# A change to a kernel

A Trainium2 kernel in raw Bass. Each change is traced through the code before it is run; then its result is given, and at the end why.

## The inputs

The reference program's inputs, by name, type and shape:

~~~text
x: float32 [12500, 128]
src: int32 [212500]
dst: int32 [212500]
edge_weight: float32 [212500]
L0_gnn_W1: float32 [128, 64]
L0_gnn_a_src1: float32 [64]
L0_gnn_a_dst1: float32 [64]
L0_gnn_b1: float32 [64]
L0_gnn_W2: float32 [64, 128]
L0_gnn_a_src2: float32 [128]
L0_gnn_a_dst2: float32 [128]
L0_gnn_b2: float32 [128]
L1_gnn_Wq: float32 [128, 128]
L1_gnn_bq: float32 [128]
L1_gnn_Wk: float32 [128, 128]
L1_gnn_bk: float32 [128]
L1_gnn_Wv: float32 [128, 128]
L1_gnn_bv: float32 [128]
L1_gnn_Wskip: float32 [128, 128]
L1_gnn_bskip: float32 [128]
L1_gnn_Wo: float32 [128, 128]
L1_gnn_bo: float32 [128]
L1_gnn_g1: float32 [128]
L1_gnn_b1: float32 [128]
L1_gnn_Wf1: float32 [128, 512]
L1_gnn_bf1: float32 [512]
L1_gnn_Wf2: float32 [512, 128]
L1_gnn_bf2: float32 [128]
L1_gnn_g2: float32 [128]
L1_gnn_b2: float32 [128]
L2_gnn_Wm: float32 [257, 128]
L2_gnn_bm: float32 [128]
L2_gnn_W1: float32 [256, 128]
L2_gnn_b1: float32 [128]
L2_gnn_W2: float32 [128, 128]
L2_gnn_b2: float32 [128]
~~~

## The kernel

This version passes the check below. Parts that the changes do not touch are left out, as marked.

~~~python
import concourse.bass as bass
from concourse import mybir
from contextlib import ExitStack
P = 128
G = 16
GE = G * P
SLOTS = 3
QUAD = 4
QUADS = G // QUAD
NT = 125
BANK = 512
BIG = 1e30
C_IN = 128
HID = 64
ROW1 = HID + 2
HEADS = 8
HD = C_IN // HEADS
FF = 512
EPS_LN = 1e-5
EPS_SM = 1e-16
# ... lines 21 to 42 left out
def build(nc, t, out):
# ... lines 44 to 46 left out
    ds = bass.ds
    N = t["x"].shape[0]
# ... lines 49 to 51 left out
    NW = N + P
    assert NG >= 2 * SLOTS
    _, CONST = constants()
# ... lines 55 to 71 left out
    def dram(name, shape, dt=fp32):
        return nc.dram_tensor(name, shape, dt, kind="Internal").ap()
    def sbuf(ctx, name, shape, dt=fp32):
        return ctx.enter_context(nc.sbuf_tensor(f"{name}_{ctx.number}", list(shape), dt))
    def psum(ctx, name, shape):
        return ctx.enter_context(nc.psum_tensor(f"{name}_{ctx.number}", list(shape), fp32))
    def sem(ctx, name):
        ctx.semaphores.append(nc.alloc_semaphore(f"{name}_{ctx.number}"))
        return ctx.semaphores[-1]
    def wait(eng, semaphore, value):
        if not isinstance(value, int) or value > 0:
            eng.wait_ge(semaphore, value)
    def wait_apart(eng, semaphore, value, past):
        if not isinstance(value, int):
            value = eng.to_reg(value)
        eng.wait_ge(*past)
        wait(eng, semaphore, value)
    def spread(ap, *dims):
        return bass.AP(ap.tensor, ap.offset, [list(ap.ap[0]), *[list(d) for d in dims]])
    def over_partitions(ap, n):
        return bass.AP(ap.tensor, ap.offset, [[0, n], *[list(d) for d in ap.ap]])
# ... lines 93 to 111 left out
        def turn(self, i):
            self.i, self.at = i, 0
# ... lines 114 to 123 left out
        def link(self, instruction, apart=False):
            self.note(instruction)
            self.settle(apart)
# ... lines 127 to 137 left out
    x1 = dram("x1", (N, C_IN))
    x2 = dram("x2", (N, C_IN))
    x3 = dram("x3", (N, C_IN))
    h1_T = dram("h1_T", (C_IN, N))
    q_rows = dram("q_rows", (NW, C_IN))
    kv_rows = dram("kv_rows", (N, 2 * C_IN))
# ... lines 144 to 146 left out
    PIECES = 2
    BLOCK = -(-N // (PIECES * G))
# ... lines 149 to 151 left out
    acc = sbuf(whole, "acc", [P, 2, NW])
# ... lines 153 to 155 left out
    ident, iota, ones = const("ident"), const("iota"), const("ones")
    def turns_of(S):
        assert N % (NT * S) == 0
        return N // (NT * S)
    def halves_of(S):
        return range(0, (S + 1) // 2), range((S + 1) // 2, S)
    def parts_loop(eng, turns, part):
        def turn(i):
            part((i, 0), None if isinstance(i, int) and i == 0 else (i - 1, 1))
            part((i, 1), (i, 0))
# ... lines 166 to 171 left out
    def parts_ahead_loop(eng, turns, part):
        def turn(i):
            last = isinstance(i, int) and i == turns - 1
            part((i, 1), (i, 0), None if isinstance(i, int) and i == 0 else (i - 1, 1))
            part(None if last else (i + 1, 0), (i, 1), (i, 0))
# ... lines 177 to 183 left out
    def node_rows(table, b):
        return table[ds(b * NT, NT), :]
    class Norm:
# ... lines 187 to 191 left out
        def statistics(self, chain, x):
            chain.link(nc.vector.bn_stats(self.stats[:], x), apart=True)
            return nc.vector.bn_aggr(self.mean_var[:], self.stats[:])
        def root(self, eps):
            return nc.scalar.activation(self.std[:], self.mean_var[:, 1:2], ACT.Sqrt, bias=eps)
        def scale(self, chain, y, x):
            chain.link(nc.vector.reciprocal(self.rstd[:], self.std[:]))
            return nc.vector.tensor_scalar(y, x, self.mean_var[:, 0:1], self.rstd[:], ALU.subtract, ALU.mult)
# ... lines 200 to 205 left out
    WIDE = 4
    TURN = WIDE * NT
    assert N % TURN == 0
    def turn_rows(table, i):
        return table[i * TURN:(i + 1) * TURN, :].rearrange("(p s) c -> p s c", s=WIDE)
    def of_tile(columns, s):
        return columns[:, s:TURN:WIDE]
    def prepare_and_first():
        TURNS = N // TURN
        TILES = NCH // P
        GROUPS = [range(a, min(a + WIDE, TILES)) for a in range(0, TILES, WIDE)]
# ... lines 217 to 220 left out
        with Phase() as ctx:
            W = dict(w=sbuf(ctx, "w", [C_IN, HID]), w_T=sbuf(ctx, "w_T", [HID, C_IN]), a=sbuf(ctx, "a", [HID, 2]),
                     to_dst=sbuf(ctx, "to_dst", [C_IN, P]), to_src=sbuf(ctx, "to_src", [C_IN, HID + 1]))
            eps = sbuf(ctx, "eps", [NT, 1])
# ... lines 225 to 230 left out
            h_T = [sbuf(ctx, f"h_T{n}", [C_IN, TURN]) for n in range(2)]
# ... lines 232 to 242 left out
            turned = [psum(ctx, f"turned{n}", [P, BANK]) for n in range(2)]
# ... lines 244 to 248 left out
            consts_in, weights_in, pads_set = (sem(ctx, n) for n in ("consts_in", "weights_in", "pads_set"))
            w_turned, w_T_copied, wa_ready, weights_ready = (
                sem(ctx, n) for n in ("w_turned", "w_T_copied", "wa_ready", "weights_ready"))
            x_in = [sem(ctx, f"x_in{n}") for n in range(3)]
            rows_stored = [sem(ctx, f"rows_stored{n}") for n in range(2)]
            stats_ready, var_ready, std_ready, rstd_ready, y_ready, h_T_turned, h_T_ready, products, rows_ready = (
# ... lines 255 to 257 left out
            steps, group_ready, unit_turned, unit_ready, edges_stored, rest_stored = (
                sem(ctx, n) for n in ("steps", "group_ready", "unit_turned", "unit_ready", "edges_stored", "rest_stored"))
# ... lines 260 to 264 left out
            with nc.Block() as block:
                @block.sync
                def _(sp):
# ... lines 268 to 271 left out
                    def load_x(i):
                        sp.dma_start(x[i % 3][:], turn_rows(t["x"], i)).then_inc(x_in[i % 3], 16)
# ... lines 274 to 276 left out
                        def load(to, ap):
                            loads_of[n] += 16
                            sp.dma_start(to, ap).then_inc(edges_in[n], 16)
# ... lines 280 to 320 left out
                def _(dve):
# ... lines 322 to 328 left out
                    def statistics(i):
# ... lines 330 to 337 left out
                    def scale(i):
# ... lines 339 to 347 left out
                    def link(instruction):
                        done[0] += 1
                        instruction.then_inc(steps, 1)
                        dve.wait_ge(steps, done[0])
# ... lines 352 to 367 left out
                    def unit_out(u):
                        n, part = UNITS[u]
                        a, b = GROUPS[n].start * P, GROUPS[n].stop * P
                        to = (idx_out, *loc_out)[part][:, a:b]
# ... lines 372 to 391 left out
                def _(act):
                    def root(i):
                        act.wait_ge(var_ready, i + 1)
                        nc.scalar.activation(std[i % 2][:], mean_var[i % 2][:, :, 1], ACT.Sqrt, bias=eps[:]).then_inc(std_ready, 1)
                    def relu(i):
                        act.wait_ge(h_T_turned, i + 1)
                        wait(act, products, i - 1)
                        nc.scalar.activation(h_T[i % 2][:], turned[i % 2][:, 0:TURN], ACT.Relu).then_inc(h_T_ready, 1)
# ... lines 400 to 412 left out
                    def store_unit(u):
                        n, part = UNITS[u]
                        cols = slice(GROUPS[n].start * P, GROUPS[n].stop * P)
# ... lines 416 to 430 left out
                def _(pe):
# ... lines 432 to 437 left out
                    def turn_y(i):
                        pe.wait_ge(y_ready, i + 1)
                        wait(pe, h_T_ready, i - 1)
                        for s in range(WIDE):
                            last = nc.tensor.transpose(of_tile(turned[i % 2], s), y[i % 2][:, s, :], ident[0:NT, 0:NT])
                        last.then_inc(h_T_turned, 1)
# ... lines 444 to 463 left out
    def nodes_second():
        S = 5
        TURNS = turns_of(S)
        HALVES = halves_of(S)
        with Phase() as ctx:
            W = gat_weights(ctx, t["L0_gnn_W2"], t["L0_gnn_a_src2"], t["L0_gnn_a_dst2"], HID, C_IN)
            bias = sbuf(ctx, "bias", [NT, HID])
            sums = [sbuf(ctx, f"sums{s}", [ROW1, NT]) for s in range(S)]
            rden = [sbuf(ctx, f"rden{s}", [NT, 1]) for s in range(S)]
            rows = [sbuf(ctx, f"rows{s}", [NT, ROW1]) for s in range(S)]
            h_T = [sbuf(ctx, f"h_T{s}", [HID, NT]) for s in range(S)]
            bank = [psum(ctx, f"bank{s}", [P, BANK]) for s in range(S)]
            node_ps = [bank[s][0:NT, 0:ROW1] for s in range(S)]
            h_T_ps = [bank[s][0:HID, ROW1:ROW1 + NT] for s in range(S)]
            dst_ps = [bank[s][:, ROW1 + NT:ROW1 + 2 * NT] for s in range(S)]
            src_ps = [bank[s][0:NT, ROW1 + 2 * NT:ROW1 + 2 * NT + 1] for s in range(S)]
            weights_in, w_turned, w_T_copied = (sem(ctx, n) for n in ("weights_in", "w_turned", "w_T_copied"))
            wa_ready, weights_ready = (sem(ctx, n) for n in ("wa_ready", "weights_ready"))
            steps = [[sem(ctx, f"steps{n}_{half}") for half in range(2)] for n in range(2)]
            stored = [sem(ctx, f"stored{s}") for s in range(S)]
            sums_ready, node_ready, h_ready, h_T_turned, h_T_ready, products, rows_ready = (
                sem(ctx, n) for n in ("sums_ready", "node_ready", "h_ready", "h_T_turned", "h_T_ready",
                                      "products", "rows_ready"))
            with nc.Block() as block:
                @block.sync
                def _(sp):
# ... lines 490 to 493 left out
                    def turn(i):
                        for s in range(S):
                            sp.wait_ge(rows_ready, i * S + s + 1)
                            sp.wait_ge(weights_in, 64)
                            sp.dma_start(node_rows(table1, i * S + s), rows[s][:]).then_inc(stored[s], 16)
                    turns_loop(sp, TURNS, turn)
                    for s in range(S):
                        sp.wait_ge(stored[s], 16 * TURNS)
                @block.vector
                def _(dve):
# ... lines 504 to 509 left out
                    nc.vector.tensor_copy(W["to_dst"][:], spread(W["wa_ps"][:, 1:2], [0, P])).then_inc(weights_ready, 1)
                    def normalise(i, half, chain):
                        for s in HALVES[half]:
                            dve.wait_ge(node_ready, i * S + s + 1)
                            wait(dve, stored[s], i * 16)
# ... lines 515 to 520 left out
                            nc.vector.tensor_scalar(h, h, 0.0, None, ALU.max).then_inc(h_ready, 1)
                    chains = [[Chain(dve, steps[n][half]) for half in range(2)] for n in range(2)]
                    def part(first, second):
                        if first:
                            one = chains[0][first[1]]
                            one.turn(first[0])
                            normalise(*first, one)
                    parts_loop(dve, TURNS, part)
                @block.scalar
                def _(act):
                    act.wait_ge(weights_ready, 1)
                    def copy_sums(i, half):
                        for s in HALVES[half]:
                            wait(act, node_ready, i * S - S + s + 1)
                            nc.scalar.activation(sums[s][:], acc[0:ROW1, 0, ds((i * S + s) * NT, NT)], ACT.Copy).then_inc(sums_ready, 1)
                    def copy_h(i, half):
                        for s in HALVES[half]:
                            act.wait_ge(h_T_turned, i * S + s + 1)
                            nc.scalar.activation(h_T[s][:], h_T_ps[s], ACT.Copy).then_inc(h_T_ready, 1)
                    def copy_products(i, half):
                        for s in HALVES[half]:
                            act.wait_ge(products, i * S + s + 1)
                            nc.scalar.activation(acc[:, 1, ds((i * S + s) * NT, NT)], dst_ps[s], ACT.Copy)
                            nc.scalar.activation(rows[s][:, HID:HID + 1], src_ps[s], ACT.Copy).then_inc(rows_ready, 1)
                    def part(first, second):
                        if first:
                            copy_sums(*first)
                        if second:
                            copy_h(*second)
                            copy_products(*second)
                    parts_loop(act, TURNS, part)
                @block.tensor
                def _(pe):
                    pe.wait_ge(weights_in, 64)
                    nc.tensor.transpose(W["w_T_ps"][:], W["w"][:], ident[0:HID, 0:HID]).then_inc(w_turned, 1)
                    pe.wait_ge(w_T_copied, 1)
                    nc.tensor.matmul(W["wa_ps"][:], W["w_T"][:], W["a"][:], start=True, stop=True).then_inc(wa_ready, 1)
                    pe.wait_ge(weights_ready, 1)
                    def turn_sums(i, half):
                        for s in HALVES[half]:
                            pe.wait_ge(sums_ready, i * S + s + 1)
                            wait(pe, rows_ready, i * S - S + s + 1)
                            nc.tensor.transpose(node_ps[s], sums[s][:], ident[0:ROW1, 0:ROW1]).then_inc(node_ready, 1)
                    def turn_h(i, half):
                        for s in HALVES[half]:
                            wait_apart(pe, h_ready, i * S + s + 1, (weights_ready, 1))
                            nc.tensor.transpose(h_T_ps[s], rows[s][:, 0:HID], ident[0:NT, 0:NT]).then_inc(h_T_turned, 1)
                    def multiply(i, half):
                        for s in HALVES[half]:
                            pe.wait_ge(h_T_ready, i * S + s + 1)
                            nc.tensor.matmul(src_ps[s], h_T[s][:], W["to_src"][:, 0:1],
                                             start=True, stop=True)
                            nc.tensor.matmul(dst_ps[s], W["to_dst"][:], h_T[s][:], start=True, stop=True).then_inc(products, 1)
# ... lines 574 to 580 left out
                    parts_loop(pe, TURNS, part)
    def by_feature(ap):
        return ap.rearrange("(f a) -> f a", a=1)
    def head_major_to_dim_major(ap):
        return spread(ap, [1, HD], [HD, HEADS])
    def load_by_dim(load, to, ap, n):
        for d in range(HD):
            load(to[d * HEADS:(d + 1) * HEADS, :], bass.AP(ap.tensor, ap.offset + d * n, [[HD * n, HEADS], [1, n]]))
    class Rows:
        def __init__(self, ctx, name, eps):
            buffers = lambda n, *shape: [sbuf(ctx, f"{name}_{n}{m}", list(shape)) for m in range(2)]
            self.eps = eps
            self.stats = buffers("stats", NT, WIDE, 6)
            self.mean_var = buffers("mean_var", NT, WIDE, 2)
            self.std, self.rstd, self.shift = (buffers(n, NT, WIDE) for n in ("std", "rstd", "shift"))
            self.stats_ready, self.var_ready, self.std_ready, self.rstd_ready, self.shift_ready = (
                sem(ctx, f"{name}_{n}") for n in ("stats_ready", "var_ready", "std_ready", "rstd_ready", "shift_ready"))
        def statistics(self, dve, n, rows):
            for s in range(WIDE):
                last = nc.vector.bn_stats(self.stats[n % 2][:, s, :], rows[:, s, :])
            last.then_inc(self.stats_ready, 1)
            dve.wait_ge(self.stats_ready, n + 1)
            for s in range(WIDE):
                last = nc.vector.bn_aggr(self.mean_var[n % 2][:, s, :], self.stats[n % 2][:, s, :])
            last.then_inc(self.var_ready, 1)
        def root(self, act, n):
            act.wait_ge(self.var_ready, n + 1)
            nc.scalar.activation(self.std[n % 2][:], self.mean_var[n % 2][:, :, 1], ACT.Sqrt, bias=self.eps[:]).then_inc(self.std_ready, 1)
        def factors(self, dve, n, shift=True):
            dve.wait_ge(self.std_ready, n + 1)
            nc.vector.reciprocal(self.rstd[n % 2][:], self.std[n % 2][:]).then_inc(self.rstd_ready, 1)
            dve.wait_ge(self.rstd_ready, n + 1)
            if shift:
                nc.vector.scalar_tensor_tensor(self.shift[n % 2][:], self.mean_var[n % 2][:, :, 0], -1.0, self.rstd[n % 2][:],
                                               ALU.mult, ALU.mult).then_inc(self.shift_ready, 1)
        def act_scale(self, act, n, to, rows, kind=ACT.Identity):
            act.wait_ge(self.shift_ready, n + 1)
            for s in range(WIDE):
                last = nc.scalar.activation(to[:, s, :], rows[:, s, :], kind,
# ... lines 620 to 630 stand in the diff
            b_qkv = sbuf(ctx, "b_qkv", [NT, QKV])
# ... lines 632 to 794 stand in the diff
        def __init__(self, ctx, heads, begun):
            self.heads, self.rows, self.begun = heads, heads * G, begun
            H, R = self.heads, self.rows
            self.start = [sbuf(ctx, f"start{n}", [R, P]) for n in range(SLOTS)]
            self.end = [sbuf(ctx, f"end{n}", [R, P]) for n in range(SLOTS)]
            self.one = [sbuf(ctx, f"one{n}", [H, G]) for n in range(SLOTS)]
            self.score = sbuf(ctx, "score", [P, R])
            self.run_max = sbuf(ctx, "run_max", [R, P])
            self.shift = sbuf(ctx, "shift", [R, P])
            self.last = sbuf(ctx, "last", [R, G])
            self.over_chunks = [sbuf(ctx, f"over_chunks{n}", [H, G + 1]) for n in range(SLOTS)]
            self.before = sbuf(ctx, "before", [R, 1])
            self.before_all = sbuf(ctx, "before_all", [R, G])
            self.expo = sbuf(ctx, "expo", [R, P + 1])
            self.exps = sbuf(ctx, "exps", [R, P + 1])
            self.scales = sbuf(ctx, "scales", [R, G])
            self.rescale = [sbuf(ctx, f"rescale{n}", [P, G]) for n in range(SLOTS)]
            self.turned = psum(ctx, "turned", [R, P])
            self.small = psum(ctx, "small", [P, 3 * G + R])
            if heads == 1:
                self.pick_chunk, self.pick_head = const("ident", R, G), const("ones", R, 1)
                self.pick_row, self.pick_feature = const("ones", 1, R), const("ones", R, P)
            else:
                self.pick_chunk, self.pick_head = const("chunk_of_row"), const("head_of_row")
                self.pick_row, self.pick_feature = const("row_of_head", H), const("feature_of_row")
            names = ("score_ready", "turned_ready", "last_ready", "by_head", "running", "by_row",
                     "shifted", "exps_ready", "scales_ready", "by_edge", "weights_ready")
            (self.score_ready, self.turned_ready, self.last_ready, self.by_head, self.running,
             self.by_row, self.shifted, self.exps_ready, self.scales_ready, self.by_edge,
             self.weights_ready) = (sem(ctx, n) for n in names)
            self.structure_in = [sem(ctx, f"structure_in{n}") for n in range(SLOTS)]
            self.LOADS = 3
        def load(self, sp, g, slot):
# ... lines 828 to 830 left out
            rows = chunk_starts(g) if H == 1 else seg_start[ds(g * G, G), :, :].rearrange("c h e -> (c h) e")
            sp.dma_start(self.start[slot][:], rows).then_inc(mine, 16)
            sp.dma_start(self.end[slot][:, 0:P - 1], rows[:, 1:P]).then_inc(mine, 16)
            sp.dma_start(self.one[slot][:], over_partitions(one_seg[ds(g * G, G)], H)).then_inc(mine, 16)
# ... lines 835 to 838 left out
        def dve_last(self, dve, chain, g, slot):
            dve.wait_ge(self.structure_in[slot], (uses(g, slot) + 1) * (16 * self.LOADS))
            dve.wait_ge(self.turned_ready, g + 1)
            chain.link(nc.vector.tensor_tensor_scan(self.run_max[:], self.start[slot][:], self.turned[:], -BIG, ALU.add, ALU.max))
            nc.vector.tensor_scalar(self.last[:], self.pick_chunk, self.run_max[:, P - 1:P], None, ALU.mult).then_inc(self.last_ready, 1)
        def dve_running(self, dve, chain, g, slot):
# ... lines 845 to 848 left out
            nc.vector.tensor_tensor_scan(now[:, 1:G + 1], self.one[slot][:], self.small[0:H, 0:G], before[:, G:G + 1], ALU.add, ALU.max).then_inc(self.running, 1)
        def dve_before(self, dve, chain, g):
            dve.wait_ge(self.by_row, g + 1)
            chain.note(nc.vector.tensor_tensor(self.before_all[:], self.small[0:self.rows, G:2 * G], self.pick_chunk, ALU.mult))
        def dve_pick_before(self, chain):
            chain.settle()
            chain.note(nc.vector.tensor_reduce(self.before[:], self.before_all[:], axis=AX.X, op=ALU.add))
        def dve_maxima(self, chain, slot):
            chain.settle()
            chain.note(nc.vector.tensor_tensor_scan(self.run_max[:], self.start[slot][:], self.turned[:], self.before[:], ALU.add, ALU.max))
        def dve_shifts(self, chain, slot):
            back = lambda ap: spread(ap[:, P - 1:P], [-1, P])
            chain.settle()
            chain.note(nc.vector.tensor_tensor_scan(back(self.shift), back(self.end[slot]), back(self.run_max), -BIG, ALU.add, ALU.max))
# ... lines 863 to 872 left out
        def dve_scales(self, dve, g):
            dve.wait_ge(self.exps_ready, g + 1)
            nc.vector.tensor_scalar(self.scales[:], self.pick_chunk, self.exps[:, P:P + 1], None, ALU.mult).then_inc(self.scales_ready, 1)
        def pe_turn(self, pe, g):
            pe.wait_ge(self.begun, 1)
            pe.wait_ge(self.score_ready, g + 1)
            nc.tensor.transpose(self.turned[:], self.score[:], ident).then_inc(self.turned_ready, 1)
# ... lines 880 to 928 left out
        _, values = nc.values_load_multi_w_load_instructions(
            base[0:1, ds(c, n)], engines=engines, min_val=0, max_val=N,
            skip_runtime_bounds_check_because="a dst, or N for padding")
        return values
    def edges_gat(first):
        with Phase() as ctx:
# ... lines 935 to 952 left out
            first, steps = sem(ctx, "first"), sem(ctx, "steps")
            distance, hot_ready, summed, added = (sem(ctx, n) for n in ("distance", "hot_ready", "summed", "added"))
            AFTER = {1: "score", 3: "last", 5: "running", 7: "shift", 11: "scales", 14: "weights"}
            with nc.Block() as block:
# ... lines 957 to 976 left out
                def _(pool):
                    pool_gathers_in_line(pool, idx_in, summed, G, table1, idx, rows)
                @block.vector
                def _(dve):
# ... lines 981 to 1002 left out
                    def add(g, slot, k, at):
# ... lines 1004 to 1052 left out
                def _(act):
                    act.wait_ge(fixed_in, 48)
                    def one_hot(g, slot, j):
# ... lines 1056 to 1062 left out
                        for n in range(QUAD):
                            k = j * QUAD + n
                            last = nc.scalar.activation(hot[j % 2][:, n, :], hot[j % 2][:, n, :], ACT.Relu,
                                                        bias=weight[slot][:, k:k + 1], scale=minus[slot][:, k:k + 1])
# ... lines 1067 to 1099 left out
    def edges_transformer():
        with Phase() as ctx:
# ... lines 1102 to 1118 left out
            steps, distance, hot_ready, hot_T_turned, hot_T_ready, q_expanded, multiplied = (
                sem(ctx, n) for n in ("steps", "distance", "hot_ready", "hot_T_turned", "hot_T_ready",
                                      "q_expanded", "multiplied"))
# ... lines 1122 to 1126 left out
            with nc.Block() as block:
# ... lines 1128 to 1157 left out
                def _(pool):
                    pool_gathers(pool, begun, idx_in, summed, G, kv_rows, idx, rows, parts=QUADS)
                @block.vector
                def _(dve):
# ... lines 1162 to 1180 left out
                    def add(g, slot, j, n, at):
# ... lines 1182 to 1340 left out
        TURNS = N // TURN
# ... lines 1342 to 1370 left out
            den_ready, rden_ready = sem(ctx, "den_ready"), sem(ctx, "rden_ready")
            h_in, x_in, x_stored = ([sem(ctx, f"{n}{m}") for m in range(3)] for n in ("h_in", "x_in", "x_stored"))
            h_stored, z_stored = ([sem(ctx, f"{n}{m}") for m in range(2)] for n in ("h_stored", "z_stored"))
# ... lines 1374 to 1400 left out
                    def load_x(n):
                        sp.dma_start(x[n % 3][:], turn_rows(x1, n)).then_inc(x_in[n % 3], 16)
# ... lines 1403 to 1445 left out
                    def shift_x(n):
                        pool.wait_ge(x_in[n % 3], 16 * (n // 3 + 1))
                        nc.gpsimd.tensor_tensor(x[n % 3][:], x[n % 3][:], over_tiles(shift2), ALU.add).then_inc(x_shifted, 1)
# ... lines 1449 to 1575 left out
                    def project(n):
                        pe.wait_ge(conv_ready, n + 1)
                        pe.wait_ge(h_in[n % 3], 16 * (n // 3 + 1))
                        wait(pe, r_ready, n)
                        nc.tensor.matmul(r_T_ps, w_out[:], conv[n % 2][:], start=True, stop=False)
                        nc.tensor.matmul(r_T_ps, w_res[:], h_T[n % 3][:], start=False, stop=True).then_inc(projected, 1)
# ... lines 1582 to 1614 left out
                    def turn_y(n):
                        pe.wait_ge(y_ready, n + 1)
                        pe.wait_ge(out2_ready, min(n + 3, TURNS))
                        to_columns(back_ps, y[n % 2]).then_inc(y_turned, 1)
# ... lines 1619 to 1696 left out
                def _(pool):
                    pool_gathers_in_line(pool, idx_in, messages, QUADS, zs_rows, idx, rows)
# ... lines 1699 to 1772 left out
        S = 5
        TURNS = turns_of(S)
        HALVES = halves_of(S)
# ... lines 1776 to 1791 left out
            weights_in, eps_set = (sem(ctx, n) for n in ("weights_in", "eps_set"))
# ... lines 1793 to 1811 left out
                    def load_x(b, s):
                        sp.dma_start(x[s][:], node_rows(x2, b)).then_inc(x_in[s], 16)
# ... lines 1814 to 1832 left out
                    def part(first, second):
                        if first:
                            next_z(*first)
                        if second:
                            store(*second)
# ... lines 1838 to 1858 left out
                    def scale(i, half, chain):
                        for s in HALVES[half]:
                            dve.wait_ge(std_ready, i * S + s + 1)
                            norm[s].scale(chain, h[s][:], xn[s][:]).then_inc(y_ready, 1)
# ... lines 1863 to 1884 left out
                    def root(i, half):
                        for s in HALVES[half]:
                            act.wait_ge(var_ready, i * S + s + 1)
                            norm[s].root(eps[:]).then_inc(std_ready, 1)
                    def relu(i, half):
                        for s in HALVES[half]:
                            act.wait_ge(y_ready, i * S + s + 1)
                            nc.scalar.activation(h[s][:], h[s][:], ACT.Relu).then_inc(h_ready, 1)
# ... lines 1893 to 1940 left out
                def _(sp):
                    sp.dma_start(idx[:], src_idx).then_inc(idx_in, 16)
                    sp.dma_start(base[:], win_base.rearrange("(a c) -> a c", a=1)).then_inc(fixed_in, 16)
                    groups_loop(sp, lambda g, slot: load_edges(sp, g, slot, local, dst_local, local_in, hot_ready))
                @block.gpsimd
                def _(pool):
                    pool_gathers_in_line(pool, idx_in, summed, G, h3_rows, idx, rows)
# ... lines 1948 to 1988 left out
        S = 5
        TURNS = turns_of(S)
        HALVES = halves_of(S)
# ... lines 1992 to 1999 left out
            x_in, stored = ([sem(ctx, f"{n}{s}") for s in range(S)] for n in ("x_in", "stored"))
            sums_ready, turned, out_ready = (sem(ctx, n) for n in ("sums_ready", "turned", "out_ready"))
# ... lines 2002 to 2004 left out
                    def load_x(b, s):
                        sp.dma_start(x[s][:], node_rows(x3, b)).then_inc(x_in[s], 16)
# ... lines 2007 to 2035 left out
                    def part(first, second):
                        if second:
                            result(*second)
# ... lines 2039 to 2047 left out
                    def part(first, second):
                        if first:
                            copy_sums(*first)
# ... lines 2051 to 2059 left out
                    def part(first, second):
                        if first:
                            turn_sums(*first)
# ... lines 2063 to 2089 left out
~~~

## The check

Each version is built for the chip and then run in the instruction-level simulator with its race detector on. The run must end, and the outputs must be finite and agree with the reference within bounds. A version can fail by a data race, a semaphore race, a deadlock, NaN or inf, wrong values, a read of memory that it has not written, or a refusal by the build. The simulator fills memory that was never written with NaN and refuses most reads of bytes that still belong to an earlier tile. The race detector takes semaphore waits and drains, with what follows from them, as order. Queue order serves between TensorE's matmuls and transposes, except in the row-tile case below; on another engine it does not order a compute instruction's write after an earlier compute instruction's read, whatever the distance. It also counts as data races, when nothing orders them, two engines on one PSUM bank and 32-partition quadrant, reads included; two matmuls from different row tiles of one tiling mode into one bank and quadrant; and two Pool instructions in which different Q7 cores both read or both write the same 16 partitions, the cores being counted from each operand's start partition. A wait on an engine's compute instruction covers its earlier compute instructions. Most reads of SBUF or PSUM bytes last written under another tensor's name are refused, padding included.

## Change 1, to the kernel above

~~~diff
--- before.py
+++ after.py
@@ -620,11 +620,9 @@
                                             bias=self.shift[n % 2][:, s:s + 1], scale=self.rstd[n % 2][:, s:s + 1])
             return last
     def nodes_third():
-        S = 4
-        TURNS = turns_of(S)
-        HALVES = halves_of(S)
+        TURNS = N // TURN
+        QKV = 3 * C_IN
         with Phase() as ctx:
-            QKV = 3 * C_IN
             w_gat = sbuf(ctx, "w_gat", [ROW1, C_IN + 1])
             bias = sbuf(ctx, "bias", [NT, C_IN])
             w_qkv = sbuf(ctx, "w_qkv", [C_IN, QKV])
@@ -632,163 +630,174 @@
             w_v_raw = sbuf(ctx, "w_v_raw", [C_IN, C_IN])
             b_v_raw = sbuf(ctx, "b_v_raw", [NT, C_IN])
             eps = sbuf(ctx, "eps", [NT, 1])
-            sums = [sbuf(ctx, f"sums{s}", [ROW1, NT]) for s in range(S)]
-            rden = [sbuf(ctx, f"rden{s}", [NT, 1]) for s in range(S)]
-            x = [sbuf(ctx, f"x{s}", [NT, C_IN]) for s in range(S)]
-            xn = [sbuf(ctx, f"xn{s}", [NT, C_IN]) for s in range(S)]
-            norm = [Norm(ctx, "norm", s) for s in range(S)]
-            h = [sbuf(ctx, f"h{s}", [NT, C_IN]) for s in range(S)]
-            h_T = [sbuf(ctx, f"h_T{s}", [C_IN, NT]) for s in range(S)]
-            qkv = [sbuf(ctx, f"qkv{s}", [NT, QKV]) for s in range(S)]
-            bank = [psum(ctx, f"bank{s}", [P, BANK]) for s in range(S)]
-            conv_ps = [bank[s][0:NT, 0:C_IN + 1] for s in range(S)]
-            h_T_ps = [bank[s][:, C_IN + 1:C_IN + 1 + NT] for s in range(S)]
-            qkv_ps = [psum(ctx, f"qkv_ps{s}", [NT, QKV]) for s in range(S)]
-            weights_in, weights_ready = (sem(ctx, n) for n in ("weights_in", "weights_ready"))
-            steps = [[sem(ctx, f"steps{n}_{half}") for half in range(2)] for n in range(2)]
-            x_in = [sem(ctx, f"x_in{s}") for s in range(S)]
-            stored = [sem(ctx, f"stored{s}") for s in range(S)]
-            x_stored = [sem(ctx, f"x_stored{s}") for s in range(S)]
-            sums_ready, conv_ready, var_ready, std_ready, y_ready, h_T_turned, h_T_ready, projected, qkv_ready = (
-                sem(ctx, n) for n in ("sums_ready", "conv_ready", "var_ready", "std_ready", "y_ready",
-                                      "h_T_turned", "h_T_ready", "projected", "qkv_ready"))
-            LOADS, STORES = 8, 3
+            buffers = lambda name, n, *shape: [sbuf(ctx, f"{name}{m}", list(shape)) for m in range(n)]
+            rden = buffers("rden", 2, NT, WIDE)
+            x, xn = (buffers(n, 3, NT, WIDE, C_IN) for n in ("x", "xn"))
+            y, q = (buffers(n, 2, NT, WIDE, C_IN) for n in ("y", "q"))
+            kv = buffers("kv", 2, NT, WIDE, 2 * C_IN)
+            h_T = buffers("h_T", 2, C_IN, TURN)
+            norm = Rows(ctx, "norm", eps)
+            conv_ps = psum(ctx, "conv_ps", [P, 2, BANK])
+            h_T_ps = psum(ctx, "h_T_ps", [P, BANK])
+            qkv_ps = [psum(ctx, f"qkv_ps{s}", [P, BANK]) for s in range(WIDE)]
+            CONV = C_IN + 1
+            conv = [conv_ps[0:NT, s // 2, s % 2 * CONV:(s % 2 + 1) * CONV] for s in range(WIDE)]
+            dens = spread(conv_ps[0:NT, 0, C_IN:CONV], [BANK, 2], [CONV, 2])
+            weights_in, gat_in, gat_set, gat_ready, weights_ready = (
+                sem(ctx, n) for n in ("weights_in", "gat_in", "gat_set", "gat_ready", "weights_ready"))
+            x_in, x_stored = ([sem(ctx, f"{n}{m}") for m in range(3)] for n in ("x_in", "x_stored"))
+            h_stored, q_stored, kv_stored = ([sem(ctx, f"{n}{m}") for m in range(2)] for n in ("h_stored", "q_stored", "kv_stored"))
+            (convolved, den_ready, rden_ready, x_shifted, xn_ready, y_ready, turned, h_ready, projected, q_copied, q_ready,
+             kv_ready) = (sem(ctx, n) for n in ("convolved", "den_ready", "rden_ready", "x_shifted", "xn_ready", "y_ready",
+                                                "turned", "h_ready", "projected", "q_copied", "q_ready", "kv_ready"))
+            LOADS = 6
+            cols = lambda n: slice(n * TURN, (n + 1) * TURN)
+            there = lambda n: 0 <= n < TURNS
             with nc.Block() as block:
                 @block.sync
                 def _(sp):
-                    load = lambda to, ap: sp.dma_start(to, ap, allow_slow_non_contiguous=True).then_inc(weights_in, 16)
-                    sp.wait_ge(weights_ready, 1)
-                    load(w_gat[0:HID, 0:C_IN], t["L0_gnn_W2"])
-                    load(bias[:], over_partitions(t["L0_gnn_b2"], NT))
+                    def load_x(n):
+                        sp.dma_start(x[n % 3][:], turn_rows(t["x"], n)).then_inc(x_in[n % 3], 16)
+                    sp.wait_ge(gat_set, 1)
+                    sp.dma_start(w_gat[0:HID, 0:C_IN], t["L0_gnn_W2"]).then_inc(gat_in, 16)
+                    sp.dma_start(bias[:], over_partitions(t["L0_gnn_b2"], NT)).then_inc(gat_in, 16)
+                    load_x(0)
+                    load = lambda to, ap: sp.dma_start(to, ap).then_inc(weights_in, 16)
                     load(w_qkv[:, 0:C_IN], t["L1_gnn_Wq"])
                     load(w_qkv[:, C_IN:2 * C_IN], t["L1_gnn_Wk"])
                     load(w_v_raw[:], t["L1_gnn_Wv"])
+                    load_x(1)
                     load(b_qkv[:, 0:C_IN], over_partitions(t["L1_gnn_bq"], NT))
                     load(b_qkv[:, C_IN:2 * C_IN], over_partitions(t["L1_gnn_bk"], NT))
                     load(b_v_raw[:], over_partitions(t["L1_gnn_bv"], NT))
-                    load_x = lambda b, s: sp.dma_start(x[s][:], node_rows(t["x"], b)).then_inc(x_in[s], 16)
-                    for s in range(S):
-                        load_x(s, s)
-                    def store_x(i, half):
-                        for s in HALVES[half]:
-                            b = i * S + s
-                            wait_apart(sp, var_ready, b + 1, (weights_ready, 1))
-                            sp.dma_start(node_rows(x1, b), xn[s][:]).then_inc(x_stored[s], 16)
-                            if not (isinstance(i, int) and i == TURNS - 1):
-                                load_x(b + S, s)
-                    def store_projections(i, half):
-                        for s in HALVES[half]:
-                            wait_apart(sp, h_T_ready, i * S + s + 1, (weights_ready, 1))
-                            sp.dma_start(h1_T[:, ds((i * S + s) * NT, NT)], h_T[s][:]).then_inc(stored[s], 16)
-                        for s in HALVES[half]:
-                            b = i * S + s
-                            wait_apart(sp, qkv_ready, b + 1, (weights_ready, 1))
-                            sp.dma_start(node_rows(q_rows, b), qkv[s][:, 0:C_IN]).then_inc(stored[s], 16)
-                            sp.dma_start(node_rows(kv_rows, b), qkv[s][:, C_IN:QKV]).then_inc(stored[s], 16)
-                    def part(first, second):
-                        if first:
-                            store_x(*first)
-                        if second:
-                            store_projections(*second)
-                    parts_loop(sp, TURNS, part)
-                    for s in range(S):
-                        sp.wait_ge(stored[s], 16 * STORES * TURNS)
-                        sp.wait_ge(x_stored[s], 16 * TURNS)
+                    load_x(2)
+                    for k in range(-1, TURNS + 1):
+                        if there(k + 1):
+                            sp.wait_ge(xn_ready, k + 2)
+                            sp.dma_start(turn_rows(x1, k + 1), xn[(k + 1) % 3][:]).then_inc(x_stored[(k + 1) % 3], 16)
+                            if there(k + 4):
+                                load_x(k + 4)
+                        if there(k - 1):
+                            sp.wait_ge(h_ready, k)
+                            sp.dma_start(h1_T[:, cols(k - 1)], h_T[(k - 1) % 2][:]).then_inc(h_stored[(k - 1) % 2], 16)
+                            sp.wait_ge(kv_ready, WIDE * k)
+                            sp.dma_start(turn_rows(kv_rows, k - 1), kv[(k - 1) % 2][:]).then_inc(kv_stored[(k - 1) % 2], 16)
+                            sp.wait_ge(q_ready, k)
+                            sp.dma_start(turn_rows(q_rows[0:N, :], k - 1), q[(k - 1) % 2][:]).then_inc(q_stored[(k - 1) % 2], 16)
+                    for m in range(3):
+                        sp.wait_ge(x_stored[m], 16 * len(range(m, TURNS, 3)))
+                    for m in range(2):
+                        for stored in (h_stored, q_stored, kv_stored):
+                            sp.wait_ge(stored[m], 16 * len(range(m, TURNS, 2)))
+                @block.gpsimd
+                def _(pool):
+                    over_tiles = lambda row: spread(row, [0, WIDE], [1, C_IN])
+                    def shift_x(n):
+                        pool.wait_ge(x_in[n % 3], 16 * (n // 3 + 1))
+                        nc.gpsimd.tensor_tensor(x[n % 3][:], x[n % 3][:], over_tiles(bias[:]), ALU.add).then_inc(x_shifted, 1)
+                    def add_bias(n):
+                        pool.wait_ge(q_copied, WIDE * (n + 1))
+                        nc.gpsimd.tensor_tensor(q[n % 2][:], q[n % 2][:], over_tiles(b_qkv[:, 0:C_IN]), ALU.add).then_inc(q_ready, 1)
+                    pool.wait_ge(gat_in, 32)
+                    shift_x(0)
+                    shift_x(1)
+                    pool.wait_ge(weights_ready, 1)
+                    for n in range(TURNS):
+                        if n + 2 < TURNS:
+                            shift_x(n + 2)
+                        add_bias(n)
                 @block.vector
                 def _(dve):
                     nc.vector.memset(eps[:], EPS_LN)
-                    nc.vector.memset(w_gat[:], 0.0).then_inc(weights_ready, 1)
-                    dve.wait_ge(weights_ready, 1)
-                    nc.vector.tensor_copy(w_gat[:, C_IN:C_IN + 1], ident[0:ROW1, ROW1 - 1:ROW1])
-                    dve.wait_ge(weights_in, 16 * LOADS)
-                    nc.vector.tensor_scalar(w_qkv[:, 0:C_IN], w_qkv[:, 0:C_IN], HD ** -0.5, None, ALU.mult)
-                    nc.vector.tensor_scalar(b_qkv[:, 0:C_IN], b_qkv[:, 0:C_IN], HD ** -0.5, None, ALU.mult)
-                    dims = lambda ap: ap.rearrange("p (d h) -> p d h", h=HEADS)
-                    nc.vector.tensor_copy(dims(w_qkv[:, 2 * C_IN:QKV]), head_major_to_dim_major(w_v_raw[:]))
-                    nc.vector.tensor_copy(dims(b_qkv[:, 2 * C_IN:QKV]), head_major_to_dim_major(b_v_raw[:])).then_inc(weights_ready, 1)
-                    dve.wait_ge(weights_ready, 2)
-                    def new_x(i, half, chain):
-                        for s in HALVES[half]:
-                            dve.wait_ge(conv_ready, i * S + s + 1)
-                            wait(dve, x_stored[s], i * 16)
-                            chain.link(nc.vector.tensor_scalar(rden[s][:], conv_ps[s][:, C_IN:C_IN + 1], EPS_SM, None, ALU.add))
-                            chain.link(nc.vector.reciprocal(rden[s][:], rden[s][:]))
-                            last = nc.vector.scalar_tensor_tensor(xn[s][:], conv_ps[s][:, 0:C_IN], rden[s][:],
-                                                                  bias[:], ALU.mult, ALU.add)
-                            chain.link(last)
-                            dve.wait_ge(x_in[s], i * 16 + 16)
-                            chain.link(nc.vector.tensor_tensor(xn[s][:], xn[s][:], x[s][:], ALU.add))
-                            norm[s].statistics(chain, xn[s][:]).then_inc(var_ready, 1)
-                    def scale(i, half, chain):
-                        for s in HALVES[half]:
-                            dve.wait_ge(std_ready, i * S + s + 1)
-                            norm[s].scale(chain, h[s][:], xn[s][:]).then_inc(y_ready, 1)
-                    def add_bias(i, half):
-                        for s in HALVES[half]:
-                            dve.wait_ge(projected, i * S + s + 1)
-                            wait(dve, stored[s], i * (16 * STORES))
-                            nc.vector.tensor_tensor(qkv[s][:], qkv_ps[s][:], b_qkv[:], ALU.add).then_inc(qkv_ready, 1)
-                    chains = [[Chain(dve, steps[n][half], (weights_ready, 2)) for half in range(2)] for n in range(2)]
-                    def part(first, second):
-                        if second:
-                            two = chains[1][second[1]]
-                            two.turn(second[0])
-                            scale(*second, two)
-                        if first:
-                            one = chains[0][first[1]]
-                            one.turn(first[0])
-                            new_x(*first, one)
-                        if second:
-                            add_bias(*second)
-                    parts_loop(dve, TURNS, part)
+                    nc.vector.memset(w_gat[:], 0.0).then_inc(gat_set, 1)
+                    dve.wait_ge(gat_set, 1)
+                    nc.vector.tensor_copy(w_gat[:, C_IN:C_IN + 1], ident[0:ROW1, ROW1 - 1:ROW1]).then_inc(gat_ready, 1)
+                    def new_x(n):
+                        dve.wait_ge(convolved, n + 1)
+                        nc.vector.tensor_scalar(rden[n % 2][:], dens, EPS_SM, None, ALU.add).then_inc(den_ready, 1)
+                        dve.wait_ge(den_ready, n + 1)
+                        nc.vector.reciprocal(rden[n % 2][:], rden[n % 2][:]).then_inc(rden_ready, 1)
+                        dve.wait_ge(rden_ready, n + 1)
+                        dve.wait_ge(x_shifted, n + 1)
+                        wait(dve, x_stored[n % 3], 16 * (n // 3))
+                        wait(dve, y_ready, n - 2)
+                        for s in range(WIDE):
+                            last = nc.vector.scalar_tensor_tensor(xn[n % 3][:, s, :], conv[s][:, 0:C_IN], rden[n % 2][:, s:s + 1],
+                                                                  x[n % 3][:, s, :], ALU.mult, ALU.add)
+                        last.then_inc(xn_ready, 1)
+                        dve.wait_ge(xn_ready, n + 1)
+                        norm.statistics(dve, n, xn[n % 3])
+                    def add_bias(n):
+                        wait(dve, kv_stored[n % 2], 16 * (n // 2))
+                        for s in range(WIDE):
+                            dve.wait_ge(projected, WIDE * n + s + 1)
+                            nc.vector.tensor_tensor(kv[n % 2][:, s, :], qkv_ps[s][0:NT, C_IN:QKV], b_qkv[:, C_IN:QKV], ALU.add).then_inc(kv_ready, 1)
+                    for k in range(-1, TURNS + 1):
+                        if there(k + 1):
+                            new_x(k + 1)
+                            norm.factors(dve, k + 1)
+                        if k == 0:
+                            dve.wait_ge(weights_in, 16 * LOADS)
+                            nc.vector.tensor_scalar(w_qkv[:, 0:C_IN], w_qkv[:, 0:C_IN], HD ** -0.5, None, ALU.mult)
+                            nc.vector.tensor_scalar(b_qkv[:, 0:C_IN], b_qkv[:, 0:C_IN], HD ** -0.5, None, ALU.mult)
+                            dims = lambda ap: ap.rearrange("p (d h) -> p d h", h=HEADS)
+                            nc.vector.tensor_copy(dims(w_qkv[:, 2 * C_IN:QKV]), head_major_to_dim_major(w_v_raw[:]))
+                            nc.vector.tensor_copy(dims(b_qkv[:, 2 * C_IN:QKV]), head_major_to_dim_major(b_v_raw[:])).then_inc(weights_ready, 1)
+                            dve.wait_ge(weights_ready, 1)
+                        if there(k - 1):
+                            add_bias(k - 1)
                 @block.scalar
                 def _(act):
-                    act.wait_ge(weights_ready, 2)
-                    def copy_sums(i, half):
-                        for s in HALVES[half]:
-                            wait(act, conv_ready, i * S - S + s + 1)
-                            nc.scalar.activation(sums[s][:], acc[0:ROW1, 0, ds((i * S + s) * NT, NT)], ACT.Copy).then_inc(sums_ready, 1)
-                    def root(i, half):
-                        for s in HALVES[half]:
-                            act.wait_ge(var_ready, i * S + s + 1)
-                            norm[s].root(eps[:]).then_inc(std_ready, 1)
-                    def relu(i, half):
-                        for s in HALVES[half]:
-                            act.wait_ge(h_T_turned, i * S + s + 1)
-                            wait(act, stored[s], i * (16 * STORES))
-                            nc.scalar.activation(h_T[s][:], h_T_ps[s], ACT.Relu).then_inc(h_T_ready, 1)
-                    def part(first, second):
-                        if first:
-                            copy_sums(*first)
-                        if second:
-                            relu(*second)
-                        if first:
-                            root(*first)
-                    parts_loop(act, TURNS, part)
+                    def copy_q(n):
+                        wait(act, q_stored[n % 2], 16 * (n // 2))
+                        for s in range(WIDE):
+                            act.wait_ge(projected, WIDE * n + s + 1)
+                            nc.scalar.activation(q[n % 2][:, s, :], qkv_ps[s][0:NT, 0:C_IN], ACT.Copy).then_inc(q_copied, 1)
+                    def copy_h(n):
+                        act.wait_ge(turned, n + 1)
+                        wait(act, projected, WIDE * (n - 1))
+                        wait(act, h_stored[n % 2], 16 * (n // 2))
+                        nc.scalar.activation(h_T[n % 2][:], h_T_ps[:, 0:TURN], ACT.Copy).then_inc(h_ready, 1)
+                    for k in range(-1, TURNS + 1):
+                        if there(k - 1):
+                            copy_q(k - 1)
+                        if there(k + 1):
+                            norm.root(act, k + 1)
+                        if there(k):
+                            copy_h(k)
+                        if there(k + 1):
+                            wait(act, turned, k)
+                            norm.act_scale(act, k + 1, y[(k + 1) % 2], xn[(k + 1) % 3], ACT.Relu).then_inc(y_ready, 1)
                 @block.tensor
                 def _(pe):
-                    pe.wait_ge(weights_ready, 2)
-                    def convolve(i, half):
-                        for s in HALVES[half]:
-                            pe.wait_ge(sums_ready, i * S + s + 1)
-                            wait(pe, var_ready, i * S - S + s + 1)
-                            nc.tensor.matmul(conv_ps[s], sums[s][:], w_gat[:], start=True, stop=True).then_inc(conv_ready, 1)
-                    def turn_y(i, half):
-                        for s in HALVES[half]:
-                            pe.wait_ge(y_ready, i * S + s + 1)
-                            nc.tensor.transpose(h_T_ps[s], h[s][:], ident[0:NT, 0:NT]).then_inc(h_T_turned, 1)
-                    def project(i, half):
-                        for s in HALVES[half]:
-                            pe.wait_ge(h_T_ready, i * S + s + 1)
-                            wait(pe, qkv_ready, i * S - S + s + 1)
-                            nc.tensor.matmul(qkv_ps[s][:], h_T[s][:], w_qkv[:], start=True, stop=True).then_inc(projected, 1)
-                    def part(first, second):
-                        if first:
-                            convolve(*first)
-                        if second:
-                            turn_y(*second)
-                            project(*second)
-                    parts_loop(pe, TURNS, part)
+                    pe.wait_ge(gat_ready, 1)
+                    pe.wait_ge(gat_in, 32)
+                    def convolve(n):
+                        wait(pe, xn_ready, n)
+                        for s in range(WIDE):
+                            last = nc.tensor.matmul(conv[s], of_tile(acc[0:ROW1, 0, cols(n)], s), w_gat[:], start=True, stop=True)
+                        last.then_inc(convolved, 1)
+                    def project(n):
+                        pe.wait_ge(h_ready, n + 1)
+                        for s in range(WIDE):
+                            wait(pe, q_copied, WIDE * (n - 1) + s + 1)
+                            wait(pe, kv_ready, WIDE * (n - 1) + s + 1)
+                            nc.tensor.matmul(qkv_ps[s][0:NT, 0:QKV], of_tile(h_T[n % 2], s), w_qkv[:], start=True, stop=True).then_inc(projected, 1)
+                    def turn_y(n):
+                        pe.wait_ge(y_ready, n + 1)
+                        wait(pe, h_ready, n)
+                        for s in range(WIDE):
+                            last = nc.tensor.transpose(of_tile(h_T_ps, s), y[n % 2][:, s, :], ident[0:NT, 0:NT])
+                        last.then_inc(turned, 1)
+                    for k in range(-1, TURNS + 1):
+                        if there(k + 1):
+                            convolve(k + 1)
+                        if k == 1:
+                            pe.wait_ge(weights_ready, 1)
+                        if there(k - 1):
+                            project(k - 1)
+                        if there(k):
+                            turn_y(k)
     def chunk_starts(g):
         return start_row[ds(g * GE, GE)].rearrange("(c e) -> c e", e=P)
     class Softmax:
~~~

### Trace

1. Hunks in order.
- Phase header: `S`, `HALVES` go; `TURNS = N // TURN`, with `TURN` 500.
- Buffers: per-tile buffers become four-tile ones: `x`, `xn` x3; `y`, `q`, `kv`, `h_T`, `rden` x2; `Rows` replaces `Norm`. PSUM: `conv_ps` 2 banks, `h_T_ps` 1, `qkv_ps` 4.
- Semaphores: new counters, and stores and loads counted per slot.
- sync: unrolled over k from -1 to TURNS.
- gpsimd: new block, adds `bias` into `x` and the q bias into `q`.
- vector: `new_x`, `factors`, weights at k = 0, and a kv-only `add_bias`.
- scalar: new `copy_q`; `root`, `copy_h`, `act_scale` with Relu.
- tensor: `convolve`, `project`, `turn_y`, reading `acc` directly with step 4.

2. PSUM shapes. Each `conv[s]` has 129 columns, two per bank, 258 of 512. `qkv_ps[s]` takes 384 columns in its own bank. Seven banks are declared. `dens` starts at column 128 with steps [512,2],[129,2], which gives columns 128 and 257 of both banks, the four denominators. The free count of 4 equals `rden`'s; how the builder compares [NT,4] with [NT,2,2] is not printed.

3. First writes. `w_gat` is zeroed (`gat_set`), then DMA and the ident column fill disjoint columns; PE waits `gat_ready` 1 and `gat_in` 32. Pool reads `bias` after `gat_in` 32, both loads in full. `w_qkv` and `b_qkv` are loaded by six DMAs, and DVE waits 96. PE waits `weights_ready` at k = 1 before `project(0)`, and Pool waits it before `add_bias(0)`. `eps` is set by an early DVE memset; `root` waits `var_ready`, a later DVE instruction. Every first read has its writer.

4. Is there a deadlock?
- k = -1: convolve(0), new_x(0), root(0), factors(0), act_scale(0).
- k = 0: PE convolve(1) waits `xn_ready` 1, turn_y(0) waits `y_ready` 1. ACT does root(1), then copy_h(0), then act_scale(1). DVE does new_x(1), factors(1), weights.
- k = 1: convolve(2) waits `xn_ready` 2, project(0) waits `h_ready` 1. ACT copy_q(0) waits `projected` 1 to 4, then root(2). DVE factors(2) waits root(2), which needs only PE's project(0); that has weights since DVE's k = 0. Then add_bias(0).
- k = 2: project(1) waits `q_copied` and `kv_ready` s+1, both from k = 1. `shift_x(3)` follows Pool `add_bias(0)`, which needs `q_copied` 4 from ACT k = 1; load_x(3) needs `xn_ready` 1.
- k = TURNS: SP needs `kv_ready` 4·TURNS and `q_ready` TURNS, both produced there.
No cycle appears.

5. Do slots get overwritten early? `xn[n%3]`: last read by act_scale(n-3), whose `y_ready` n-2 is waited, and by a store covered by `x_stored`. `y[(k+1)%2]`: `turned` k covers turn_y(k-1). `h_T[n%2]`: `projected` 4(n-1) covers project(n-2), and `h_stored` covers the DMA. `x[n%3]`: load_x(n+3) follows `xn_ready` n+1. `rstd` and `shift`: factors(n) waits `std_ready` n+1; on ACT root(n) comes after act_scale(n-1), so reads at n-2 are done. `mean_var`, rewritten at n, was read by DVE in factors(n-2), then `shift_ready`, act_scale(n-2), root(n-1), and DVE's wait in factors(n-1). All close.

6. Can a counter be met by the wrong increments? The x loads and stores use three semaphores per stream, the others two. Slot 0's second `x_in` increment is issued after `xn_ready` 1, which follows Pool's wait for 16 through `x_shifted`. `q_stored` and `kv_stored` are waited in full before their slot is refilled. Only one store per slot semaphore is in flight.

7. PSUM between PE and the readers. convolve(n) waits `xn_ready` n, the end of DVE's reads. turn_y(n) waits `h_ready` n. project(n) waits both `q_copied` and `kv_ready` at 4(n-1)+s+1. PE is ordered against both readers.

8. The two readers against each other. ACT: `nc.scalar.activation(q[n % 2][:, s, :], qkv_ps[s][0:NT, 0:C_IN], ACT.Copy)` after `act.wait_ge(projected, WIDE * n + s + 1)`. DVE: `tensor_tensor(kv..., qkv_ps[s][0:NT, C_IN:QKV], ...)` after the same `projected` value. Different columns, but one bank and the same four quadrants. The Trainium skill's PSUM page says a ScalarE read and a VectorE read on one bank and quadrant collide, disjoint columns included. Is there an order from elsewhere?

9. Middle trip, k = 5: ACT runs copy_q(4), then root(6). DVE runs factors(6), which waits `std_ready` 7, and only then add_bias(4). That wait is on an ACT instruction behind copy_q(4), and so covers it. The reads are ordered there, for every k with `there(k + 1)`.

10. Last trips. At k = TURNS-1, `there(TURNS)` is false, so `new_x`, `factors` and `root` are skipped. DVE goes straight to add_bias(TURNS-2), whose waits are `kv_stored` (an SP DMA of kv from turn TURNS-4, if any) and `projected`. ACT goes to copy_q(TURNS-2) with `q_stored` and `projected`. DVE's last ACT wait was `std_ready` TURNS, from root(TURNS-1) in trip TURNS-2, before copy_q(TURNS-2). Nothing in ACT's queue waits for this `kv_ready`. At k = TURNS the same holds for turn TURNS-1: copy_q(TURNS-1) and add_bias(TURNS-1) are both released by the same matmul's increment. project(TURNS-1) waits for turn TURNS-2 reads, but that orders earlier turns only, not the two readers of one turn. The order is missing in the last two turns, for all four banks.

11. Remaining places. The old block had a single reader of `qkv_ps` on DVE, so the removed code needed no such order. Pool touches only SBUF. The stores wait for `q_ready`, `kv_ready` and `h_ready`, and the final waits cover each slot.

12. Weighing: slots, counters and the wait cycle close. The unordered pair ACT/DVE on `qkv_ps[s]` exists on every schedule in turns TURNS-2 and TURNS-1, since both start on the same `projected` value. The builder's view of `dens` is a lesser doubt. The forecast is a race report for a PSUM bank conflict.

Verdict before the run: it fails with a data race (chance of passing: 7 in 100).

### Result

The version failed with a data race.

~~~text
PsumBankConflict: PSUM bank conflict (core 0): Activation READ(qkv_ps0_6) and the earlier DVE READ(qkv_ps0_6) both use PSUM bank 3, partitions 0-31, and nothing orders them: the earlier instruction is DVE instruction #11292 and engine Activation is only synchronized with DVE instructions through #11288.
Prior Instruction I-23539 : DVE TensorTensor wait:S[projected_6]>=93 out=[dt.float32@kv1_6_set:[[1024, 125], [1, 256]]] in=[dt.float32@qkv_ps0_6_set+128:[[512, 125], [1, 256]], dt.float32@b_qkv_6_set+128:[[384, 125], [1, 256]]] op=AluOpType.add  update:S[kv_ready_6]++1
Current Instruction I-24054 : ACT Activation wait:S[projected_6]>=93 out=[dt.float32@q1_6_set:[[512, 125], [1, 128]]] in=[dt.float32@qkv_ps0_6_set:[[512, 125], [1, 128]], 0, 1, 0] func=ActivationFunctionType.Copy  update:S[q_copied_6]++1
~~~

## Trying a fix

Step 10 found this fault: both instructions wait `projected` 93 = 4·23 + 0 + 1, turn 23 at s = 0, on bank 3. Activation knows DVE only through #11288, short of #11292. DVE should wait for `q_copied`, which also covers the matmul.

~~~diff
--- before.py
+++ after.py
@@ -731,5 +731,5 @@
                         wait(dve, kv_stored[n % 2], 16 * (n // 2))
                         for s in range(WIDE):
-                            dve.wait_ge(projected, WIDE * n + s + 1)
+                            dve.wait_ge(q_copied, WIDE * n + s + 1)
                             nc.vector.tensor_tensor(kv[n % 2][:, s, :], qkv_ps[s][0:NT, C_IN:QKV], b_qkv[:, C_IN:QKV], ALU.add).then_inc(kv_ready, 1)
                     for k in range(-1, TURNS + 1):
~~~

The count `WIDE * n + s + 1` of `q_copied` is reached only when ACT has read this bank, after its own wait for the matmul, so all four banks are ordered in every turn. The new edge closes no cycle: `copy_q(n)` needs `project(n)` and stores of turn n-2, none of which waits for `add_bias(n)`. `q_copied` rises on ACT alone, in order. The remaining risk is a second fault that the first report hid, or values never compared so far. Chance of passing: 88 in 100.

The patched version passed the check.

The run confirms that making DVE's add wait for ACT's copy of the same tile ends the report; the patched version was not run on a chip. The patch cures the fault in all four banks. While `there(k + 1)` holds, `std_ready` already gave this order, so the new wait adds order only in the last two turns: there a tile's add now follows its copy, and with it the wait of `copy_q` for `q_stored`. The printed lines show no other place to mend.

## Why change 1 failed

The check's stated rule decides the case: two engines on one PSUM bank and quadrant conflict, reads included, unless something orders them. Before the change DVE alone read `qkv_ps`, so no such order was needed.

On a chip the values can go wrong too (not run): the Trainium skill's PSUM page measures ScalarE-read against VectorE-read at disjoint columns as `PSUM_COLLISION`, with mostly wrong data.

The trace in hindsight. The verdict was right, and steps 8 to 10 decided it. The asserts on N, which must divide by 500 and by 625, make TURNS a multiple of 5; with 25, the reported turn is step 10's TURNS-2.

Step 3 is false in "`w_qkv` and `b_qkv` are loaded by six DMAs": four fill them, and two fill `w_v_raw` and `b_v_raw`; the wait of 96 is right. Step 4 is false in "which needs only PE's project(0)": `root(2)` also waits for `var_ready` 3 from `new_x(2)`, which DVE has issued by then, so no cycle follows. Step 2's doubt about `dens` is settled: the build accepted it, and the patched version keeps that line. Step 12 rightly ranked it low.

To carry over. When a change lets two engines access one PSUM bank and 32-partition quadrant, reads and disjoint columns included, find what orders the two accesses of the same turn, and repeat the search for the last trips, where guarded calls drop out together with the waits that supplied the order.
